# A change to a kernel

A Trainium2 kernel in raw Bass. Each change is traced through the code before it is run; then its result is given, and at the end why.

## The inputs

From the reference program:

~~~python
kernel_name = 'mk_adj_ffn_d1_adj_r2_f9a23a'
~~~

The reference program's inputs, by name, type and shape:

~~~text
x: float32 [64, 128, 128]
adj: int32 [128, 128]
L0_gnn_W: float32 [4, 128, 32]
L0_gnn_a: float32 [4, 64]
L0_ffn_Wr: float32 [128, 8]
L0_ffn_br: float32 [8]
L0_ffn_W1: float32 [8, 128, 256]
L0_ffn_b1: float32 [8, 256]
L0_ffn_W2: float32 [8, 256, 128]
L0_ffn_b2: float32 [8, 128]
L0_ffn_gamma: float32 [128]
L0_ffn_beta: float32 [128]
~~~

## The kernel

This version passes the check below. Parts that the changes do not touch are left out, as marked.

~~~python
from contextlib import ExitStack
import concourse.bass as bass
from concourse import mybir
F32 = mybir.dt.float32
BF16 = mybir.dt.bfloat16
U32 = mybir.dt.uint32
I32 = mybir.dt.int32
ALU = mybir.AluOpType
ACT = mybir.ActivationFunctionType
AX = mybir.AxisListType
P = 128
HEADS, HS = 4, 32
COLS = HS + 2
WHC = HEADS * COLS
PARTS = 3
GRP = 4
EPS = 1e-5
ALPHA = 0.2
MASK = -float(2 ** 53)
R_EI, R_HOT, R_EJ, R_MAX = 0, PARTS, PARTS + PARTS * HEADS, 2 * PARTS + PARTS * HEADS
def gat_moe_kernel(nc, x, adj, gat_w, gat_a, wr, br, w1, b1, w2, b2, gamma, beta,
                   ident_c, select_c, onehot_c, ej_dram, em_dram, id_dram, tw_dram, out):
    NB = x.shape[0]
    E, _, FF = w1.shape
    FC = FF // P
    GROUPS = NB // GRP
    HALF = NB // 2
    HCOLS = HALF * HEADS
    CAP = float(-(-NB * P * 5 // (4 * E)))
    SLOTW = FF + FC
    with ExitStack() as ctx:
        def sb(name, shape, dt=F32):
            return ctx.enter_context(nc.sbuf_tensor(name, shape, dt))
        def sem(name):
            return ctx.enter_context(nc.semaphore(name))
        X = sb("X", [P, NB * P])
        WH = sb("WH", [P, NB * WHC])
        ROWS = sb("ROWS", [P, NB * 512], BF16)
        LX = sb("LX", [P, NB * P], BF16)
        ident = sb("ident", [P, P])
        identb = sb("identb", [P, P], BF16)
        ident4 = sb("ident4", [P, 512], BF16)
        mask4 = sb("mask4", [P, 512], BF16)
        selects = sb("selects", [P, 3 * P], BF16)
        sel_ej, sel_max, sel_b2 = (selects[:, P * n:P * n + P] for n in range(3))
        wx = sb("wx", [P, WHC])
        stats = sb("stats", [P, 2, GRP * 6])
        mv = sb("mv", [P, 2, GRP * 2])
        rstd = sb("rstd", [P, 2, GRP])
        mv2 = sb("mv2", [P, NB * 2])
        rstd2 = sb("rstd2", [P, NB])
        neg_half = sb("neg_half", [P, GRP])
        slot_a = sb("slot_a", [P, 2, 512])
        slot_b = sb("slot_b", [P, 2, 512])
        mx = sb("mx", [P, NB * HEADS])
        parts = sb("parts", [P, 2 * PARTS, P], BF16)
# ... lines 57 to 66 left out
        zs = sb("zs", [P, 2, 512])
        zsum = sb("zsum", [P, NB])
        onehotf, selectf = lre[:, 0, :], lre[:, 1, 0:3 * P]
        abc, wa = dif[:, 0, 0:2 * P], dif[:, 1, 0:2 * P]
        onehot = prb[:, 0, 0:256].bitcast(BF16)
        adji, maskf = hexp[:, 0, 0:P].bitcast(I32), hexp[:, 1, 0:P]
        table_at = 0
        def table(words, rows=NB * 3 // 4):
# ... lines 75 to 93 left out
        ones = sb("ones", [P, P])
        ids = sb("ids", [1, 2 * NB], U32)
        wtok = sb("wtok", [P, 2 * NB])
        PS = ctx.enter_context(nc.psum_tensor("PS", [P, 8, 512], F32))
        ld_x = [sem("ld_x0"), sem("ld_x1")]
        ld_c, ld_adj, ld_w, ld_f = sem("ld_c"), sem("ld_adj"), sem("ld_w"), sem("ld_f")
        setup_done = sem("setup_done")
        zeroed, hot_cast, hot_laid = sem("zeroed"), sem("hot_cast"), sem("hot_laid")
        consts, chain, wx_ready, ones_set = sem("consts"), sem("chain"), sem("wx_ready"), sem("ones_set")
        b1_turned, b1_laid = sem("b1_turned"), sem("b1_laid")
        b2_parts, b2_zero, b2_laid = sem("b2_parts"), sem("b2_zero"), sem("b2_laid")
        a_stats, a_mv, a_rstd = sem("a_stats"), sem("a_mv"), sem("a_rstd")
        a_xn, a_xnT, a_xT, a_wh, a_kept = sem("a_xn"), sem("a_xnT"), sem("a_xT"), sem("a_wh"), sem("a_kept")
        s_parts, s_turned, s_kept = sem("s_parts"), sem("s_turned"), sem("s_kept")
        ej_out, ej_rows, em_out, em_rows = sem("ej_out"), sem("ej_rows"), sem("em_out"), sem("em_rows")
        t_ps, t_mx = sem("t_ps"), sem("t_mx")
        x_ps, x_mp, x_l, x_d, x_p, x_av = (sem(f"x_{n}") for n in ("ps", "mp", "l", "d", "p", "av"))
        x_rec, x_hn, x_hm, x_he, x_el, x_x1 = (sem(f"x_{n}") for n in ("rec", "hn", "hm", "he", "el", "x1"))
        x_st, x_mv, x_kmv, x_keep, x_rs, x_z, x_zt, x_ze, x_zm = (
            sem(f"x_{n}") for n in ("st", "mv", "kmv", "keep", "rs", "z", "zt", "ze", "zm"))
        r_mm, r_sub, r_exp, r_top, r_dram, r_load = (sem(f"r_{n}") for n in ("mm", "sub", "exp", "top", "dram", "load"))
        f_w, f_h, f_g, f_p, f_z, f_r1, f_r, f_st = (
            sem(f"f_{n}") for n in ("w", "h", "g", "p", "z", "r1", "r", "st"))
        f_mv, f_rs, f_y, f_xb, f_o = (sem(f"f_{n}") for n in ("mv", "rs", "y", "xb", "o"))
        stored = [sem("stored0"), sem("stored1")]
        ln_x = X[:, :]
        def wait(eng, s, n):
            if isinstance(n, int) and n <= 0:
                return
            eng.wait_ge(s, n)
        def wait_apart(eng, s, n):
            if not isinstance(n, int):
                eng.reg_alu(counts[eng], n - 1, 1, ALU.add)
                n = counts[eng]
                eng.wait_ge(setup_done, 1)
                eng.wait_ge(setup_done, 1)
            wait(eng, s, n)
        def groups(eng, step, lo, hi, peel, drain):
            for n in range(lo, lo + peel):
                step(n, n % 2)
            with eng.Fori((lo + peel) // 2, hi // 2) as i:
                for q in range(2):
                    step(i * 2 + q, q)
            for n in range(hi, hi + drain):
                step(n, n % 2)
        def due(n, lo=0, hi=GROUPS):
            return not isinstance(n, int) or lo <= n < hi
        def at(n, width, count=1):
            return bass.ds(n * width, width * count)
        def batches(tile, b, count=GRP):
            return tile[:, at(b, P, count)]
# ... lines 145 to 149 left out
        def y_of(q, k, j):
            return PS[:, 4 + 2 * q + k // 2, ((k % 2) * 2 + j) * P:((k % 2) * 2 + j + 1) * P]
        def hid(k):
            return prb[:, k, :] if k < 2 else hexp[:, k - 2, :]
# ... lines 154 to 157 left out
        block = ctx.enter_context(nc.Block())
        @block.sync
        def _(sp):
            for c in range(2):
                b = c * HALF
                sp.dma_start(ln_x[:, b * P:(b + HALF) * P].rearrange("p (b f) -> p b f", f=P),
                             x[b:b + HALF].rearrange("b p f -> p b f")).then_inc(ld_x[c], 16)
                if c == 0:
                    sp.dma_start(wx[:, :].rearrange("p (h c) -> p h c", c=COLS)[:, :, 0:HS],
                                 gat_w.rearrange("h f d -> f h d")).then_inc(ld_w, 16)
                    sp.dma_start(abc[:, :], gat_a.rearrange("h d -> (h d)").partition_broadcast(P)).then_inc(ld_w, 16)
                    sp.dma_start(ident[:, :], ident_c).then_inc(ld_c, 16)
                    sp.dma_start(selectf[:, :], select_c).then_inc(ld_c, 16)
                    sp.dma_start(onehotf[:, :], onehot_c).then_inc(ld_c, 16)
                    sp.dma_start(adji[:, :], adj).then_inc(ld_adj, 16)
            sp.wait_ge(hot_cast, 1)
            sp.wait_ge(zeroed, 2)
            hot = onehot[R_HOT:R_EJ, :].unsqueeze(1).to_broadcast([R_EJ - R_HOT, NB, 512])
            sp.dma_start(ROWS[R_HOT:R_EJ, :].rearrange("p (b c) -> p b c", c=512), hot).then_inc(hot_laid, 16)
            for c in range(2):
                rows = slice(c * HCOLS, (c + 1) * HCOLS)
                sp.wait_ge(s_kept, c + 1)
                sp.dma_start(ej_dram[:, rows, :].rearrange("p r t -> r p t"), partsT[:, 0:PARTS, :]).then_inc(ej_out, 16)
                sp.wait_ge(ej_out, 16 * (c + 1))
                sp.dma_start(ROWS[R_EJ:R_MAX, c * HALF * 512:(c + 1) * HALF * 512],
                             ej_dram[:, rows, :].rearrange("p r t -> p (r t)")).then_inc(ej_rows, 16)
                for p in range(PARTS):
                    r0 = R_HOT + HEADS * p
                    sp.dma_start(LX[r0:r0 + HEADS, c * HALF * P:(c + 1) * HALF * P].rearrange("h (b t) -> h b t", t=P),
                                 ej_dram[p, rows, :].rearrange("(b h) t -> h b t", h=HEADS)).then_inc(ej_rows, 16)
            for c in range(2):
                rows = slice(c * HCOLS, (c + 1) * HCOLS)
                cols = slice(c * HALF * 512, (c + 1) * HALF * 512)
# ... lines 191 to 193 left out
                for k, r0 in ((0, R_EI), (1, R_MAX)):
                    sp.dma_start(ROWS[r0:r0 + PARTS, cols],
                                 em_dram[PARTS * k:PARTS * k + PARTS, rows, :].rearrange("p r t -> p (r t)")
                                 ).then_inc(em_rows, 16)
            sp.wait_ge(x_mp, NB * 3 // 4)
            sp.dma_start(b2f[:, :], b2.rearrange("e d -> (e d)").partition_broadcast(1)).then_inc(ld_f, 16)
            sp.dma_start(b1rows[:, :], b1.rearrange("e (c p) -> (e c) p", p=P)).then_inc(ld_f, 16)
            sp.dma_start(wrt[:, :], wr).then_inc(ld_f, 16)
# ... lines 202 to 226 left out
        def _(pool):
            as3 = lambda v: v.rearrange("p (b f) -> p b f", f=P)
            def inverse_std(n, q, done):
                nc.gpsimd.tensor_scalar(rstd[:, q, :], mv[:, q, 1:2 * GRP:2], EPS, None, ALU.add).then_inc(done, 1)
                wait(pool, done, 2 * n + 1)
                nc.gpsimd.tensor_tensor(rstd[:, q, :], rstd[:, q, :], neg_half[:, :], ALU.pow).then_inc(done, 1)
            def normalise(n, dst, mean, inv, done):
                wide = lambda v: v.unsqueeze(2).to_broadcast([P, GRP, P])
                nc.gpsimd.tensor_tensor(as3(dst), as3(batches(X, n * GRP)), wide(mean), ALU.subtract).then_inc(done, 1)
                wait_apart(pool, done, 2 * n + 1)
                nc.gpsimd.tensor_tensor(as3(dst), as3(dst), wide(inv), ALU.mult).then_inc(done, 1)
            rows32 = ROWS[:, :].bitcast(U32)
            nc.gpsimd.memset(neg_half[:, :], -0.5).then_inc(setup_done, 1)
            pool.wait_ge(setup_done, 1)
            nc.gpsimd.memset(rows32[:, NB * 128:], 0).then_inc(zeroed, 1)
            def a_step(n, q):
                wait_apart(pool, a_mv, GRP * (n + 1))
                inverse_std(n, q, a_rstd)
                wait(pool, a_rstd, 2 * (n + 1))
                wait_apart(pool, a_xnT, n - 1)
                normalise(n, slot_a[:, q, :], mv[:, q, 0:2 * GRP:2], rstd[:, q, :], a_xn)
            groups(pool, a_step, 0, GROUPS, 2, 0)
            def x_step(n, q):
                if due(n - 2):
                    g = n - 2
                    wait_apart(pool, x_el, g + 1)
                    nc.gpsimd.tensor_tensor(batches(X, g * GRP), batches(X, g * GRP), elu[:, q, :],
                                            ALU.add).then_inc(x_x1, 1)
                    wait_apart(pool, x_mv, GRP * (g + 1))
                    inverse_std(g, q, x_rs)
                    wait(pool, x_rs, 2 * (g + 1))
                    wait_apart(pool, x_zt, g - 1)
                    normalise(g, zs[:, q, :], mv[:, q, 0:2 * GRP:2], rstd[:, q, :], x_z)
                    nc.gpsimd.tensor_copy(rstd2[:, at(g, GRP)], rstd[:, q, :]).then_inc(x_keep, 1)
# ... lines 261 to 277 left out
        def _(dve):
            linked = [0]
            def link(ins):
                linked[0] += 1
                ins.then_inc(chain, 1)
                dve.wait_ge(chain, linked[0])
            rows32 = ROWS[:, :].bitcast(U32)
            nc.vector.memset(LX[:, :].bitcast(U32), 0).then_inc(ones_set, 1)
            dve.wait_ge(ones_set, 1)
            nc.vector.memset(LX[0:PARTS, :], 1.0).then_inc(ones_set, 1)
            nc.vector.memset(rows32[:, 0:NB * 128], 0).then_inc(zeroed, 1)
            nc.vector.memset(ones[:, :], 1.0).then_inc(ones_set, 1)
            dve.wait_ge(ld_c, 48)
            nc.vector.tensor_copy(identb[:, :], ident[:, :]).then_inc(consts, 1)
            nc.vector.tensor_copy(ident4[:, :].rearrange("p (r c) -> p r c", c=P),
# ... lines 293 to 307 left out
            def group_stats(n, q, source, done, done_mv, read, used, uses):
                wait(dve, read, GRP * (n - 1))
                for k in range(GRP):
                    nc.vector.bn_stats(stats[:, q, 6 * k:6 * k + 6], source(k)).then_inc(done, 1)
                wait(dve, done, GRP * (n + 1))
                wait_apart(dve, used, uses)
                for k in range(GRP):
                    nc.vector.bn_aggr(mv[:, q, 2 * k:2 * k + 2], stats[:, q, 6 * k:6 * k + 6]).then_inc(done_mv, 1)
            def a_step(n, q):
                if isinstance(n, int) and n == 0:
                    dve.wait_ge(ld_x[0], 16)
                    dve.wait_ge(ld_x[1], 16)
                group_stats(n, q, lambda k: batches(X, n * GRP + k, 1), a_stats, a_mv, a_mv, a_xn, 2 * (n - 1))
            groups(dve, a_step, 0, GROUPS, 2, 0)
            def split(values, first):
                v3 = lambda v: v.rearrange("p (n o) -> p n o", o=1)
                link(nc.vector.tensor_copy(v3(parts[:, first, :]), values))
                link(nc.vector.tensor_tensor(v3(res1[:, :]), values, v3(parts[:, first, :]), ALU.subtract))
                link(nc.vector.tensor_copy(parts[:, first + 1, :], res1[:, :]))
                nc.vector.tensor_tensor(parts[:, first + 2, :], res1[:, :], parts[:, first + 1, :],
                                        ALU.subtract).then_inc(s_parts, 1)
            for c in range(2):
                dve.wait_ge(a_kept, GROUPS * (c + 1))
                if c:
                    dve.wait_ge(s_turned, c)
# ... lines 333 to 337 left out
                nc.vector.tensor_copy(partsT[:, 0:PARTS, :].rearrange("p a b -> p (a b)"),
                                      PS[:, 7, 0:PARTS * P // 2].bitcast(BF16)).then_inc(s_kept, 1)
                link(nc.vector.memset(ej, 1.0))
            def t_step(n, q):
                for k in range(GRP):
                    b = n * GRP + k
                    wait(dve, t_ps, b + 1)
                    nc.vector.tensor_reduce(mx[:, at(b, HEADS)], PS[:, k, :].rearrange("p (h j) -> p h j", j=P),
                                            AX.X, ALU.max).then_inc(t_mx, 1)
            groups(dve, t_step, 0, GROUPS, 2, 0)
            for c in range(2):
                dve.wait_ge(t_mx, NB)
                dve.wait_ge(s_turned, 2 + c)
                s3 = lambda v: v.rearrange("p (n o) -> p n o", o=1)
                mc = mx[:, c * HCOLS:(c + 1) * HCOLS]
# ... lines 353 to 355 left out
                link(nc.vector.scalar_tensor_tensor(lr, top, 1 / ALPHA, top, ALU.mult, ALU.max))
                link(nc.vector.scalar_tensor_tensor(rmax, mc, MASK / 2, lr, ALU.is_ge, ALU.mult))
                link(nc.vector.tensor_scalar(low, mc, MASK / 2, -MASK, ALU.is_lt, ALU.mult))
                link(nc.vector.tensor_tensor(s3(eir), s3(low), ei, ALU.add))
                split(s3(eir), 0)
                dve.wait_ge(s_parts, 2 + 2 * c + 1)
                split(s3(rmax), PARTS)
                dve.wait_ge(s_turned, 2 + c + 1)
                dve.wait_ge(ej_out if c == 0 else em_out, 32 if c == 0 else 16)
                nc.vector.tensor_copy(partsT[:, :, :].rearrange("p a b -> p (a b)"),
                                      PS[:, 7, 0:PARTS * P].bitcast(BF16)).then_inc(s_kept, 1)
            def pair(u, half, g, q):
                bank = 4 + half
                avp = PS[:, bank, 0:2 * HEADS * (HS + 1)].rearrange("p (n c) -> p n c", c=HS + 1)
                wait(dve, x_av, 2 * u + 2)
                if not isinstance(u, int) or u >= 2:
                    wait(dve, x_hn, u - 1)
                nc.vector.reciprocal(rec[:, half, :].rearrange("p (n o) -> p n o", o=1), avp[:, :, HS:HS + 1]).then_inc(x_rec, 1)
                wait(dve, x_rec, u + 1)
                if half == 0:
                    wait(dve, x_el, g - 1)
                nc.vector.tensor_tensor(
                    slot_a[:, q, half * 256:half * 256 + 256].rearrange("p (n d) -> p n d", d=HS), avp[:, :, 0:HS],
                    rec[:, half, :].unsqueeze(2).to_broadcast([P, 2 * HEADS, HS]), ALU.mult).then_inc(x_hn, 1)
            def x_step(n, q):
                for k in range(GRP):
                    b = n * GRP + k
                    if due(n):
                        wait(dve, x_l, b + 1)
                        wait(dve, x_mp, b + 1)
                        wait(dve, x_p, b - 1)
                        nc.vector.tensor_tensor(dif[:, k % 2, :], lre[:, k % 2, :], PS[:, 2 + k % 2, :],
                                                ALU.add).then_inc(x_d, 1)
                    if k == 0 and due(n - 1):
                        pair(2 * n - 2, 0, n - 1, 1 - q)
                    if k == 0 and due(n - 2):
                        g = n - 2
                        wait(dve, x_he, g + 1)
                        wait(dve, x_x1, g - 1)
                        nc.vector.scalar_tensor_tensor(elu[:, q, :], hexp[:, q, :], -1.0, slot_a[:, q, :],
                                                       ALU.add, ALU.max).then_inc(x_el, 1)
                    if k == 1 and due(n - 4):
                        g = n - 4
                        wait(dve, x_ze, g + 1)
                        zt = WH[:, at(g, GRP * WHC)].rearrange("p (b c) -> p b c", c=WHC)[:, :, 0:P]
                        nc.vector.tensor_reduce(zsum[:, at(g, GRP)], zt, AX.X, ALU.add).then_inc(x_zm, 1)
                    if k == 2 and due(n - 1):
                        pair(2 * n - 1, 1, n - 1, 1 - q)
                        wait(dve, x_hn, 2 * n)
                        wait(dve, x_he, n - 2)
                        nc.vector.tensor_scalar(slot_b[:, 1 - q, :], slot_a[:, 1 - q, :], 0.0, None,
                                                ALU.min).then_inc(x_hm, 1)
                    if k == 3 and due(n - 2):
                        g = n - 2
                        wait(dve, x_x1, g + 1)
                        group_stats(g, q, lambda j: batches(X, g * GRP + j, 1), x_st, x_mv, x_mv, x_keep, g - 1)
                        wait(dve, x_mv, GRP * (g + 1))
                        nc.vector.tensor_copy(mv2[:, at(g, 2 * GRP)], mv[:, q, :]).then_inc(x_kmv, 1)
# ... lines 414 to 498 left out
            groups(dve, f_step, 0, GROUPS, 4, 2)
        @block.scalar
        def _(act):
            nc.scalar.preload_act_table(ACT.Exp)
            def a_step(n, q):
                if due(n):
                    wait(act, a_xnT, n + 1)
                    wait(act, a_wh, n - 1)
                    nc.scalar.activation(slot_b[:, q, :], PS[:, q, :], ACT.Identity).then_inc(a_xT, 1)
                if due(n - 1):
                    g, r = n - 1, 1 - q
                    wait(act, a_wh, g + 1)
                    for j in range(2):
                        nc.scalar.activation(WH[:, at(g * 2 + j, 2 * WHC)], PS[:, 2 + 2 * r + j, 0:2 * WHC],
                                             ACT.Identity).then_inc(a_kept, 1)
            groups(act, a_step, 0, GROUPS, 2, 1)
            def x_step(n, q):
                for k in range(GRP):
                    b = n * GRP + k
                    if due(n):
                        wait(act, x_ps, b + 1)
                        wait(act, x_d, b - 1)
                        nc.scalar.activation(lre[:, k % 2, :], PS[:, k % 2, :], ACT.Relu,
                                             scale=1 / ALPHA - 1).then_inc(x_l, 1)
                    if not isinstance(b, int) or 1 <= b <= NB:
                        wait(act, x_d, b)
                        wait(act, x_av, b - 2)
                        nc.scalar.activation(prb[:, (k + 1) % 2, :], dif[:, (k + 1) % 2, :], ACT.Exp,
                                             scale=ALPHA).then_inc(x_p, 1)
                    if k == 3 and due(n - 1):
                        wait(act, x_hm, n)
                        wait(act, x_el, n - 2)
                        nc.scalar.activation(hexp[:, 1 - q, :], slot_b[:, 1 - q, :], ACT.Exp).then_inc(x_he, 1)
                    if k == 3 and due(n - 3):
                        g, r = n - 3, 1 - q
                        wait(act, x_zt, g + 1)
                        zt = WH[:, at(g, GRP * WHC)].rearrange("p (b c) -> p b c", c=WHC)[:, :, 0:P]
                        nc.scalar.activation(zt, PS[:, 6 + r, :].rearrange("p (b f) -> p b f", f=P),
                                             ACT.Identity).then_inc(x_ze, 1)
# ... lines 538 to 567 left out
        def _(pe):
            pe.wait_ge(ld_c, 48)
            pe.wait_ge(wx_ready, 2)
            def a_step(n, q):
                if due(n):
                    wait(pe, a_xn, 2 * (n + 1))
                    wait(pe, a_xT, n - 1)
                    for k in range(GRP):
                        last = nc.tensor.transpose(PS[:, q, k * P:k * P + P], slot_a[:, q, k * P:k * P + P], ident[:, :])
                    last.then_inc(a_xnT, 1)
                if due(n - 1):
                    g, r = n - 1, 1 - q
                    wait(pe, a_xT, g + 1)
                    wait(pe, a_kept, 2 * (g - 1))
                    for k in range(GRP):
                        last = nc.tensor.matmul(PS[:, 2 + 2 * r + k // 2, (k % 2) * WHC:(k % 2 + 1) * WHC],
                                                slot_b[:, r, k * P:k * P + P], wx[:, :], start=True, stop=True)
                    last.then_inc(a_wh, 1)
            groups(pe, a_step, 0, GROUPS, 2, 1)
            def turn(count):
                psb = PS[:, 7, :].bitcast(BF16)
                for p in range(count):
                    last = nc.tensor.transpose(psb[:, p * P:p * P + P], parts[:, p, :], identb[:, :])
                last.then_inc(s_turned, 1)
            pe.wait_ge(consts, 4)
            for c in range(2):
                pe.wait_ge(s_parts, c + 1)
                wait(pe, s_kept, c)
                turn(PARTS)
            pe.wait_ge(hot_laid, 16)
            pe.wait_ge(ej_rows, 16 * 8)
            def t_step(n, q):
                for k in range(GRP):
                    b = n * GRP + k
                    wait(pe, t_mx, b - 3)
                    if isinstance(b, int) and b < GRP:
                        pe.wait_ge(a_kept, 2 * GROUPS)
                    nc.tensor.matmul(PS[:, k, :], identb[:, :], mask4[:, :], start=True, stop=False)
                    nc.tensor.matmul(PS[:, k, :], sel_ej, ROWS[:, at(b, 512)], start=False, stop=True).then_inc(t_ps, 1)
            groups(pe, t_step, 0, GROUPS, 2, 0)
            for c in range(2):
                pe.wait_ge(s_parts, 2 + 2 * (c + 1))
                pe.wait_ge(s_kept, 2 + c)
                turn(2 * PARTS)
            pe.wait_ge(s_kept, 4)
            pe.wait_ge(em_rows, 16 * 4)
            pe.wait_ge(ones_set, 3)
            pe.wait_ge(t_mx, NB)
            def attend(b, k, half, bank):
                wait(pe, x_p, b + 1)
                for h in range(HEADS):
                    o = half * HEADS * (HS + 1) + h * (HS + 1)
                    v = WH[:, bass.ds(b * WHC + h * COLS, HS + 1)]
                    last = nc.tensor.matmul(PS[:, bank, o:o + HS + 1], prb[:, k % 2, h * P:h * P + P], v,
                                            start=True, stop=True)
                last.then_inc(x_av, 1)
            def x_step(n, q):
                for k in range(GRP):
                    b = n * GRP + k
                    if due(n):
                        wait(pe, x_l, b - 1)
                        nc.tensor.matmul(PS[:, k % 2, :], mask4[:, 0:P], ident4[:, :], start=True, stop=False)
                        nc.tensor.matmul(PS[:, k % 2, :], LX[:, at(b, P)], ROWS[:, at(b, 512)],
                                         start=False, stop=True).then_inc(x_ps, 1)
                        wait(pe, x_d, b - 1)
                        nc.tensor.matmul(PS[:, 2 + k % 2, :], mask4[:, 0:P], ident4[:, :], start=True, stop=False)
                        nc.tensor.matmul(PS[:, 2 + k % 2, :], LX[:, at(b, P)], ROWS[:, at(b, 512)], start=False, stop=False)
                        nc.tensor.matmul(PS[:, 2 + k % 2, :], sel_max, ROWS[:, at(b, 512)],
                                         start=False, stop=True).then_inc(x_mp, 1)
                    if not isinstance(b, int) or 2 <= b < NB + 2:
                        if k < 2:
                            if k == 0:
                                wait(pe, x_hn, 2 * n - 2)
                            attend(b - 2, k, k % 2, 5)
                        else:
                            if k == 2:
                                wait(pe, x_hn, 2 * n - 1)
                            attend(b - 2, k, k % 2, 4)
                if due(n - 3):
                    g, r = n - 3, 1 - q
                    wait(pe, x_z, 2 * (g + 1))
                    wait(pe, x_ze, g - 1)
                    for k in range(GRP):
                        last = nc.tensor.transpose(PS[:, 6 + r, k * P:k * P + P], zs[:, r, k * P:k * P + P], ident[:, :])
                    last.then_inc(x_zt, 1)
            groups(pe, x_step, 0, GROUPS, 4, 4)
            pe.wait_ge(x_d, NB)
            pe.wait_ge(ld_f, 16 * (7 + FC))
# ... lines 656 to 659 left out
            nc.tensor.matmul(PS[0:NB, 1, 0:E], ones[0:NB, 0:NB], rt[:, 2, :], start=True, stop=True).then_inc(r_mm, 1)
            pe.wait_ge(r_load, 32)
            pe.wait_ge(b2_laid, 16)
            def f_step(n, q):
                for k in range(GRP):
                    if due(n):
                        b = n * GRP + k
# ... lines 667 to 693 left out
def constants(heads, parts):
    import numpy as np
    select = np.zeros((P, 3 * P), np.float32)
    select[R_EJ:R_EJ + parts, 0:P] = 1
    select[R_MAX:R_MAX + parts, P:2 * P] = -1
    select[0:parts, 2 * P:3 * P] = 1
    onehot = np.zeros((P, heads * P), np.float32)
    for p in range(parts):
        for h in range(heads):
            onehot[R_HOT + heads * p + h, h * P:(h + 1) * P] = 1
    return {"c_ident": np.eye(P, dtype=np.float32), "c_select": select, "c_onehot": onehot}
_INS = ["x", "adj", "L0_gnn_W", "L0_gnn_a", "L0_ffn_Wr", "L0_ffn_br", "L0_ffn_W1", "L0_ffn_b1", "L0_ffn_W2",
        "L0_ffn_b2", "L0_ffn_gamma", "L0_ffn_beta"]
def kernel(**inputs):
# ... lines 708 to 713 left out
    for name in _INS:
        a = _np.ascontiguousarray(inputs[name])
        arrays[f"in_{name}"] = a
        args.append(nc.dram_tensor(f"in_{name}", a.shape, _mybir.dt.from_np(a.dtype), kind="ExternalInput").ap())
    for name, a in constants(HEADS, PARTS).items():
        arrays[name] = a
        args.append(nc.dram_tensor(name, a.shape, _mybir.dt.from_np(a.dtype), kind="ExternalInput").ap())
    nb = inputs["x"].shape[0]
    for name, shape, dt in (("ej_dram", (PARTS, nb * HEADS, P), BF16), ("em_dram", (2 * PARTS, nb * HEADS, P), BF16),
                            ("id_dram", (nb, 2), U32), ("tw_dram", (nb, 2), F32)):
        args.append(nc.dram_tensor(name, shape, dt, kind="Internal").ap())
    args.append(nc.dram_tensor("out_0", (nb, P, P), F32, kind="ExternalOutput").ap())
# ... lines 726 to 729 left out
~~~

## The check

Each version is built for the chip and then run in the instruction-level simulator with its race detector on. The run must end, and the outputs must be finite and agree with the reference within bounds. A version can fail by a data race, a semaphore race, a deadlock, NaN or inf, wrong values, a read of memory that it has not written, or a refusal by the build. The simulator fills memory that was never written with NaN and refuses most reads of bytes that still belong to an earlier tile.

## Change 1, to the kernel above

~~~diff
--- before.py
+++ after.py
@@ -17,7 +17,7 @@
 EPS = 1e-5
 ALPHA = 0.2
 MASK = -float(2 ** 53)
-R_EI, R_HOT, R_EJ, R_MAX = 0, PARTS, PARTS + PARTS * HEADS, 2 * PARTS + PARTS * HEADS
+R_EJ, R_EI, R_HOT, R_MAX = 0, PARTS, 2 * PARTS, 2 * PARTS + PARTS * HEADS
 def gat_moe_kernel(nc, x, adj, gat_w, gat_a, wr, br, w1, b1, w2, b2, gamma, beta,
                    ident_c, select_c, onehot_c, ej_dram, em_dram, id_dram, tw_dram, out):
     NB = x.shape[0]
@@ -25,9 +25,11 @@
     FC = FF // P
     GROUPS = NB // GRP
     HALF = NB // 2
+    HG = GROUPS // 2
     HCOLS = HALF * HEADS
     CAP = float(-(-NB * P * 5 // (4 * E)))
     SLOTW = FF + FC
+    X_LOADS = ((0, 2 * GRP), (2 * GRP, HALF), (HALF, NB))
     with ExitStack() as ctx:
         def sb(name, shape, dt=F32):
             return ctx.enter_context(nc.sbuf_tensor(name, shape, dt))
@@ -50,6 +52,7 @@
         mv2 = sb("mv2", [P, NB * 2])
         rstd2 = sb("rstd2", [P, NB])
         neg_half = sb("neg_half", [P, GRP])
+        zero = sb("zero", [P, 1])
         slot_a = sb("slot_a", [P, 2, 512])
         slot_b = sb("slot_b", [P, 2, 512])
         mx = sb("mx", [P, NB * HEADS])
@@ -95,15 +98,17 @@
         ids = sb("ids", [1, 2 * NB], U32)
         wtok = sb("wtok", [P, 2 * NB])
         PS = ctx.enter_context(nc.psum_tensor("PS", [P, 8, 512], F32))
-        ld_x = [sem("ld_x0"), sem("ld_x1")]
+        ld_x = [sem(f"ld_x{n}") for n in range(len(X_LOADS))]
         ld_c, ld_adj, ld_w, ld_f = sem("ld_c"), sem("ld_adj"), sem("ld_w"), sem("ld_f")
         setup_done = sem("setup_done")
         zeroed, hot_cast, hot_laid = sem("zeroed"), sem("hot_cast"), sem("hot_laid")
         consts, chain, wx_ready, ones_set = sem("consts"), sem("chain"), sem("wx_ready"), sem("ones_set")
+        lx_zeroed, zero_set = sem("lx_zeroed"), sem("zero_set")
         b1_turned, b1_laid = sem("b1_turned"), sem("b1_laid")
         b2_parts, b2_zero, b2_laid = sem("b2_parts"), sem("b2_zero"), sem("b2_laid")
         a_stats, a_mv, a_rstd = sem("a_stats"), sem("a_mv"), sem("a_rstd")
-        a_xn, a_xnT, a_xT, a_wh, a_kept = sem("a_xn"), sem("a_xnT"), sem("a_xT"), sem("a_wh"), sem("a_kept")
+        a_xn_v, a_xn_p = sem("a_xn_v"), sem("a_xn_p")
+        a_xnT, a_xT, a_wh, a_kept = sem("a_xnT"), sem("a_xT"), sem("a_wh"), sem("a_kept")
         s_parts, s_turned, s_kept = sem("s_parts"), sem("s_turned"), sem("s_kept")
         ej_out, ej_rows, em_out, em_rows = sem("ej_out"), sem("ej_rows"), sem("em_out"), sem("em_rows")
         t_ps, t_mx = sem("t_ps"), sem("t_mx")
@@ -116,7 +121,8 @@
             sem(f"f_{n}") for n in ("w", "h", "g", "p", "z", "r1", "r", "st"))
         f_mv, f_rs, f_y, f_xb, f_o = (sem(f"f_{n}") for n in ("mv", "rs", "y", "xb", "o"))
         stored = [sem("stored0"), sem("stored1")]
-        ln_x = X[:, :]
+        ZSUM = 2 * HEADS * (HS + 1)
+        VB = GRP // 2
         def wait(eng, s, n):
             if isinstance(n, int) and n <= 0:
                 return
@@ -128,9 +134,11 @@
                 eng.wait_ge(setup_done, 1)
                 eng.wait_ge(setup_done, 1)
             wait(eng, s, n)
-        def groups(eng, step, lo, hi, peel, drain):
+        def groups(eng, step, lo, hi, peel, drain, between=None):
             for n in range(lo, lo + peel):
                 step(n, n % 2)
+            if between:
+                between()
             with eng.Fori((lo + peel) // 2, hi // 2) as i:
                 for q in range(2):
                     step(i * 2 + q, q)
@@ -158,28 +166,22 @@
         block = ctx.enter_context(nc.Block())
         @block.sync
         def _(sp):
-            for c in range(2):
-                b = c * HALF
-                sp.dma_start(ln_x[:, b * P:(b + HALF) * P].rearrange("p (b f) -> p b f", f=P),
-                             x[b:b + HALF].rearrange("b p f -> p b f")).then_inc(ld_x[c], 16)
-                if c == 0:
-                    sp.dma_start(wx[:, :].rearrange("p (h c) -> p h c", c=COLS)[:, :, 0:HS],
-                                 gat_w.rearrange("h f d -> f h d")).then_inc(ld_w, 16)
-                    sp.dma_start(abc[:, :], gat_a.rearrange("h d -> (h d)").partition_broadcast(P)).then_inc(ld_w, 16)
-                    sp.dma_start(ident[:, :], ident_c).then_inc(ld_c, 16)
-                    sp.dma_start(selectf[:, :], select_c).then_inc(ld_c, 16)
-                    sp.dma_start(onehotf[:, :], onehot_c).then_inc(ld_c, 16)
-                    sp.dma_start(adji[:, :], adj).then_inc(ld_adj, 16)
+            for c, (b, e) in enumerate(X_LOADS):
+                sp.dma_start(X[:, b * P:e * P].rearrange("p (b f) -> p b f", f=P),
+                             x[b:e].rearrange("b p f -> p b f")).then_inc(ld_x[c], 16)
             sp.wait_ge(hot_cast, 1)
             sp.wait_ge(zeroed, 2)
-            hot = onehot[R_HOT:R_EJ, :].unsqueeze(1).to_broadcast([R_EJ - R_HOT, NB, 512])
-            sp.dma_start(ROWS[R_HOT:R_EJ, :].rearrange("p (b c) -> p b c", c=512), hot).then_inc(hot_laid, 16)
+            hot = onehot[R_HOT:R_MAX, :].unsqueeze(1).to_broadcast([R_MAX - R_HOT, NB, 512])
+            sp.dma_start(ROWS[R_HOT:R_MAX, :].rearrange("p (b c) -> p b c", c=512), hot).then_inc(hot_laid, 16)
+            sp.wait_ge(lx_zeroed, 1)
+            one = onehot[R_EI:R_HOT, 0:P].unsqueeze(1).to_broadcast([PARTS, NB, P])
+            sp.dma_start(LX[R_EI:R_HOT, :].rearrange("p (b c) -> p b c", c=P), one).then_inc(hot_laid, 16)
             for c in range(2):
                 rows = slice(c * HCOLS, (c + 1) * HCOLS)
                 sp.wait_ge(s_kept, c + 1)
                 sp.dma_start(ej_dram[:, rows, :].rearrange("p r t -> r p t"), partsT[:, 0:PARTS, :]).then_inc(ej_out, 16)
                 sp.wait_ge(ej_out, 16 * (c + 1))
-                sp.dma_start(ROWS[R_EJ:R_MAX, c * HALF * 512:(c + 1) * HALF * 512],
+                sp.dma_start(ROWS[R_EJ:R_EI, c * HALF * 512:(c + 1) * HALF * 512],
                              ej_dram[:, rows, :].rearrange("p r t -> p (r t)")).then_inc(ej_rows, 16)
                 for p in range(PARTS):
                     r0 = R_HOT + HEADS * p
@@ -230,21 +232,24 @@
                 nc.gpsimd.tensor_scalar(rstd[:, q, :], mv[:, q, 1:2 * GRP:2], EPS, None, ALU.add).then_inc(done, 1)
                 wait(pool, done, 2 * n + 1)
                 nc.gpsimd.tensor_tensor(rstd[:, q, :], rstd[:, q, :], neg_half[:, :], ALU.pow).then_inc(done, 1)
-            def normalise(n, dst, mean, inv, done):
-                wide = lambda v: v.unsqueeze(2).to_broadcast([P, GRP, P])
-                nc.gpsimd.tensor_tensor(as3(dst), as3(batches(X, n * GRP)), wide(mean), ALU.subtract).then_inc(done, 1)
+            def normalise(n, dst, mean, inv, done, first=0):
+                wide = lambda v: v.unsqueeze(2).to_broadcast([P, GRP - first, P])
+                nc.gpsimd.tensor_tensor(as3(dst), as3(batches(X, n * GRP + first, GRP - first)), wide(mean),
+                                        ALU.subtract).then_inc(done, 1)
                 wait_apart(pool, done, 2 * n + 1)
                 nc.gpsimd.tensor_tensor(as3(dst), as3(dst), wide(inv), ALU.mult).then_inc(done, 1)
             rows32 = ROWS[:, :].bitcast(U32)
             nc.gpsimd.memset(neg_half[:, :], -0.5).then_inc(setup_done, 1)
+            nc.gpsimd.memset(zero[:, :], 0.0).then_inc(zero_set, 1)
             pool.wait_ge(setup_done, 1)
             nc.gpsimd.memset(rows32[:, NB * 128:], 0).then_inc(zeroed, 1)
             def a_step(n, q):
+                wait(pool, a_xn_v, VB * (n - 1))
                 wait_apart(pool, a_mv, GRP * (n + 1))
                 inverse_std(n, q, a_rstd)
                 wait(pool, a_rstd, 2 * (n + 1))
                 wait_apart(pool, a_xnT, n - 1)
-                normalise(n, slot_a[:, q, :], mv[:, q, 0:2 * GRP:2], rstd[:, q, :], a_xn)
+                normalise(n, slot_a[:, q, VB * P:], mv[:, q, 2 * VB:2 * GRP:2], rstd[:, q, VB:], a_xn_p, VB)
             groups(pool, a_step, 0, GROUPS, 2, 0)
             def x_step(n, q):
                 if due(n - 2):
@@ -281,11 +286,7 @@
                 linked[0] += 1
                 ins.then_inc(chain, 1)
                 dve.wait_ge(chain, linked[0])
-            rows32 = ROWS[:, :].bitcast(U32)
-            nc.vector.memset(LX[:, :].bitcast(U32), 0).then_inc(ones_set, 1)
-            dve.wait_ge(ones_set, 1)
-            nc.vector.memset(LX[0:PARTS, :], 1.0).then_inc(ones_set, 1)
-            nc.vector.memset(rows32[:, 0:NB * 128], 0).then_inc(zeroed, 1)
+            nc.vector.memset(LX[:, :].bitcast(U32), 0).then_inc(lx_zeroed, 1)
             nc.vector.memset(ones[:, :], 1.0).then_inc(ones_set, 1)
             dve.wait_ge(ld_c, 48)
             nc.vector.tensor_copy(identb[:, :], ident[:, :]).then_inc(consts, 1)
@@ -314,11 +315,18 @@
                 for k in range(GRP):
                     nc.vector.bn_aggr(mv[:, q, 2 * k:2 * k + 2], stats[:, q, 6 * k:6 * k + 6]).then_inc(done_mv, 1)
             def a_step(n, q):
-                if isinstance(n, int) and n == 0:
-                    dve.wait_ge(ld_x[0], 16)
-                    dve.wait_ge(ld_x[1], 16)
-                group_stats(n, q, lambda k: batches(X, n * GRP + k, 1), a_stats, a_mv, a_mv, a_xn, 2 * (n - 1))
-            groups(dve, a_step, 0, GROUPS, 2, 0)
+                for c, (b, _) in enumerate(X_LOADS):
+                    if isinstance(n, int) and n * GRP == b:
+                        dve.wait_ge(ld_x[c], 16)
+                if due(n):
+                    group_stats(n, q, lambda k: batches(X, n * GRP + k, 1), a_stats, a_mv, a_mv, a_xn_p, 2 * (n - 1))
+                if due(n - 1):
+                    wait(dve, a_xnT, n - 2)
+                    wait_apart(dve, a_rstd, 2 * n)
+                    for k in range(VB):
+                        nc.vector.tensor_scalar(slot_a[:, 1 - q, k * P:k * P + P], batches(X, (n - 1) * GRP + k, 1),
+                                                mv[:, 1 - q, 2 * k:2 * k + 1], rstd[:, 1 - q, k:k + 1], ALU.subtract,
+                                                ALU.mult).then_inc(a_xn_v, 1)
             def split(values, first):
                 v3 = lambda v: v.rearrange("p (n o) -> p n o", o=1)
                 link(nc.vector.tensor_copy(v3(parts[:, first, :]), values))
@@ -326,7 +334,7 @@
                 link(nc.vector.tensor_copy(parts[:, first + 1, :], res1[:, :]))
                 nc.vector.tensor_tensor(parts[:, first + 2, :], res1[:, :], parts[:, first + 1, :],
                                         ALU.subtract).then_inc(s_parts, 1)
-            for c in range(2):
+            def ej_parts(c):
                 dve.wait_ge(a_kept, GROUPS * (c + 1))
                 if c:
                     dve.wait_ge(s_turned, c)
@@ -338,15 +346,17 @@
                 nc.vector.tensor_copy(partsT[:, 0:PARTS, :].rearrange("p a b -> p (a b)"),
                                       PS[:, 7, 0:PARTS * P // 2].bitcast(BF16)).then_inc(s_kept, 1)
                 link(nc.vector.memset(ej, 1.0))
+            groups(dve, a_step, 0, HG, 4, 0)
+            groups(dve, a_step, HG, GROUPS, 4, 1, between=lambda: ej_parts(0))
+            ej_parts(1)
             def t_step(n, q):
                 for k in range(GRP):
                     b = n * GRP + k
                     wait(dve, t_ps, b + 1)
                     nc.vector.tensor_reduce(mx[:, at(b, HEADS)], PS[:, k, :].rearrange("p (h j) -> p h j", j=P),
                                             AX.X, ALU.max).then_inc(t_mx, 1)
-            groups(dve, t_step, 0, GROUPS, 2, 0)
-            for c in range(2):
-                dve.wait_ge(t_mx, NB)
+            def em_parts(c):
+                dve.wait_ge(t_mx, HALF * (c + 1))
                 dve.wait_ge(s_turned, 2 + c)
                 s3 = lambda v: v.rearrange("p (n o) -> p n o", o=1)
                 mc = mx[:, c * HCOLS:(c + 1) * HCOLS]
@@ -356,18 +366,29 @@
                 link(nc.vector.scalar_tensor_tensor(lr, top, 1 / ALPHA, top, ALU.mult, ALU.max))
                 link(nc.vector.scalar_tensor_tensor(rmax, mc, MASK / 2, lr, ALU.is_ge, ALU.mult))
                 link(nc.vector.tensor_scalar(low, mc, MASK / 2, -MASK, ALU.is_lt, ALU.mult))
+                link(nc.vector.scalar_tensor_tensor(rmax, low, 1 / ALPHA - 1, rmax, ALU.mult, ALU.add))
                 link(nc.vector.tensor_tensor(s3(eir), s3(low), ei, ALU.add))
                 split(s3(eir), 0)
                 dve.wait_ge(s_parts, 2 + 2 * c + 1)
                 split(s3(rmax), PARTS)
+            def em_keep(c):
                 dve.wait_ge(s_turned, 2 + c + 1)
                 dve.wait_ge(ej_out if c == 0 else em_out, 32 if c == 0 else 16)
                 nc.vector.tensor_copy(partsT[:, :, :].rearrange("p a b -> p (a b)"),
                                       PS[:, 7, 0:PARTS * P].bitcast(BF16)).then_inc(s_kept, 1)
+            groups(dve, t_step, 0, HG, 2, 0)
+            em_parts(0)
+            groups(dve, t_step, HG, GROUPS, 2, 0, between=lambda: em_keep(0))
+            em_parts(1)
+            em_keep(1)
+            def keep_sums(g):
+                nc.vector.tensor_copy(zsum[:, at(g, GRP)], PS[:, 4, ZSUM:ZSUM + GRP]).then_inc(x_zm, 1)
             def pair(u, half, g, q):
                 bank = 4 + half
                 avp = PS[:, bank, 0:2 * HEADS * (HS + 1)].rearrange("p (n c) -> p n c", c=HS + 1)
                 wait(dve, x_av, 2 * u + 2)
+                if half == 0 and due(g - 3):
+                    keep_sums(g - 3)
                 if not isinstance(u, int) or u >= 2:
                     wait(dve, x_hn, u - 1)
                 nc.vector.reciprocal(rec[:, half, :].rearrange("p (n o) -> p n o", o=1), avp[:, :, HS:HS + 1]).then_inc(x_rec, 1)
@@ -386,19 +407,18 @@
                         wait(dve, x_p, b - 1)
                         nc.vector.tensor_tensor(dif[:, k % 2, :], lre[:, k % 2, :], PS[:, 2 + k % 2, :],
                                                 ALU.add).then_inc(x_d, 1)
+                    if k == 0 and due(n - 4):
+                        wait(dve, x_zt, n - 3)
                     if k == 0 and due(n - 1):
                         pair(2 * n - 2, 0, n - 1, 1 - q)
+                    elif k == 0 and due(n - 4):
+                        keep_sums(n - 4)
                     if k == 0 and due(n - 2):
                         g = n - 2
                         wait(dve, x_he, g + 1)
                         wait(dve, x_x1, g - 1)
                         nc.vector.scalar_tensor_tensor(elu[:, q, :], hexp[:, q, :], -1.0, slot_a[:, q, :],
                                                        ALU.add, ALU.max).then_inc(x_el, 1)
-                    if k == 1 and due(n - 4):
-                        g = n - 4
-                        wait(dve, x_ze, g + 1)
-                        zt = WH[:, at(g, GRP * WHC)].rearrange("p (b c) -> p b c", c=WHC)[:, :, 0:P]
-                        nc.vector.tensor_reduce(zsum[:, at(g, GRP)], zt, AX.X, ALU.add).then_inc(x_zm, 1)
                     if k == 2 and due(n - 1):
                         pair(2 * n - 1, 1, n - 1, 1 - q)
                         wait(dve, x_hn, 2 * n)
@@ -499,7 +519,17 @@
             groups(dve, f_step, 0, GROUPS, 4, 2)
         @block.scalar
         def _(act):
+            act.dma_start(adji[:, :], adj).then_inc(ld_adj, 16)
+            act.dma_start(ident[:, :], ident_c).then_inc(ld_c, 16)
+            act.dma_start(wx[:, :].rearrange("p (h c) -> p h c", c=COLS)[:, :, 0:HS],
+                          gat_w.rearrange("h f d -> f h d")).then_inc(ld_w, 16)
+            act.dma_start(abc[:, :], gat_a.rearrange("h d -> (h d)").partition_broadcast(P)).then_inc(ld_w, 16)
+            act.dma_start(selectf[:, :], select_c).then_inc(ld_c, 16)
+            act.dma_start(onehotf[:, :], onehot_c).then_inc(ld_c, 16)
             nc.scalar.preload_act_table(ACT.Exp)
+            act.wait_ge(zero_set, 1)
+            nc.scalar.activation(ROWS[:, 0:NB * 256].bitcast(F32), zero[:, :].to_broadcast([P, NB * 128]),
+                                 ACT.Identity).then_inc(zeroed, 1)
             def a_step(n, q):
                 if due(n):
                     wait(act, a_xnT, n + 1)
@@ -570,7 +600,8 @@
             pe.wait_ge(wx_ready, 2)
             def a_step(n, q):
                 if due(n):
-                    wait(pe, a_xn, 2 * (n + 1))
+                    wait(pe, a_xn_v, VB * (n + 1))
+                    wait(pe, a_xn_p, 2 * (n + 1))
                     wait(pe, a_xT, n - 1)
                     for k in range(GRP):
                         last = nc.tensor.transpose(PS[:, q, k * P:k * P + P], slot_a[:, q, k * P:k * P + P], ident[:, :])
@@ -583,35 +614,35 @@
                         last = nc.tensor.matmul(PS[:, 2 + 2 * r + k // 2, (k % 2) * WHC:(k % 2 + 1) * WHC],
                                                 slot_b[:, r, k * P:k * P + P], wx[:, :], start=True, stop=True)
                     last.then_inc(a_wh, 1)
-            groups(pe, a_step, 0, GROUPS, 2, 1)
-            def turn(count):
+            def turn(count, parts_due, kept_due):
+                pe.wait_ge(s_parts, parts_due)
+                wait(pe, s_kept, kept_due)
                 psb = PS[:, 7, :].bitcast(BF16)
                 for p in range(count):
                     last = nc.tensor.transpose(psb[:, p * P:p * P + P], parts[:, p, :], identb[:, :])
                 last.then_inc(s_turned, 1)
+            groups(pe, a_step, 0, HG, 2, 0)
             pe.wait_ge(consts, 4)
-            for c in range(2):
-                pe.wait_ge(s_parts, c + 1)
-                wait(pe, s_kept, c)
-                turn(PARTS)
-            pe.wait_ge(hot_laid, 16)
-            pe.wait_ge(ej_rows, 16 * 8)
+            groups(pe, a_step, HG, GROUPS, 2, 1, between=lambda: turn(PARTS, 1, 0))
+            turn(PARTS, 2, 1)
             def t_step(n, q):
+                if isinstance(n, int) and n == 0:
+                    pe.wait_ge(a_kept, 2 * GROUPS)
+                if isinstance(n, int) and n % HG == 0:
+                    pe.wait_ge(ej_rows, 16 * 4 * (n // HG + 1))
                 for k in range(GRP):
                     b = n * GRP + k
                     wait(pe, t_mx, b - 3)
-                    if isinstance(b, int) and b < GRP:
-                        pe.wait_ge(a_kept, 2 * GROUPS)
                     nc.tensor.matmul(PS[:, k, :], identb[:, :], mask4[:, :], start=True, stop=False)
-                    nc.tensor.matmul(PS[:, k, :], sel_ej, ROWS[:, at(b, 512)], start=False, stop=True).then_inc(t_ps, 1)
-            groups(pe, t_step, 0, GROUPS, 2, 0)
-            for c in range(2):
-                pe.wait_ge(s_parts, 2 + 2 * (c + 1))
-                pe.wait_ge(s_kept, 2 + c)
-                turn(2 * PARTS)
+                    nc.tensor.matmul(PS[:, k, :], sel_ej[0:PARTS, :], ROWS[0:PARTS, at(b, 512)],
+                                     start=False, stop=True).then_inc(t_ps, 1)
+            groups(pe, t_step, 0, HG, 2, 0)
+            groups(pe, t_step, HG, GROUPS, 2, 0, between=lambda: turn(2 * PARTS, 4, 2))
+            turn(2 * PARTS, 6, 3)
             pe.wait_ge(s_kept, 4)
-            pe.wait_ge(em_rows, 16 * 4)
-            pe.wait_ge(ones_set, 3)
+            pe.wait_ge(em_rows, 16 * 2)
+            pe.wait_ge(hot_laid, 32)
+            pe.wait_ge(ones_set, 1)
             pe.wait_ge(t_mx, NB)
             def attend(b, k, half, bank):
                 wait(pe, x_p, b + 1)
@@ -621,35 +652,39 @@
                     last = nc.tensor.matmul(PS[:, bank, o:o + HS + 1], prb[:, k % 2, h * P:h * P + P], v,
                                             start=True, stop=True)
                 last.then_inc(x_av, 1)
+            def turn_z(g, r):
+                wait(pe, x_z, 2 * (g + 1))
+                wait(pe, x_ze, g - 1)
+                wait(pe, x_zm, g)
+                for k in range(GRP):
+                    nc.tensor.matmul(PS[:, 4, ZSUM + k:ZSUM + k + 1], zs[:, r, k * P:k * P + P], ones[:, 0:1],
+                                     start=True, stop=True)
+                for k in range(GRP):
+                    last = nc.tensor.transpose(PS[:, 6 + r, k * P:k * P + P], zs[:, r, k * P:k * P + P], ident[:, :])
+                last.then_inc(x_zt, 1)
             def x_step(n, q):
+                if isinstance(n, int) and n == 3:
+                    pe.wait_ge(em_rows, 16 * 4)
                 for k in range(GRP):
                     b = n * GRP + k
                     if due(n):
                         wait(pe, x_l, b - 1)
-                        nc.tensor.matmul(PS[:, k % 2, :], mask4[:, 0:P], ident4[:, :], start=True, stop=False)
                         nc.tensor.matmul(PS[:, k % 2, :], LX[:, at(b, P)], ROWS[:, at(b, 512)],
-                                         start=False, stop=True).then_inc(x_ps, 1)
+                                         start=True, stop=True).then_inc(x_ps, 1)
                         wait(pe, x_d, b - 1)
                         nc.tensor.matmul(PS[:, 2 + k % 2, :], mask4[:, 0:P], ident4[:, :], start=True, stop=False)
                         nc.tensor.matmul(PS[:, 2 + k % 2, :], LX[:, at(b, P)], ROWS[:, at(b, 512)], start=False, stop=False)
                         nc.tensor.matmul(PS[:, 2 + k % 2, :], sel_max, ROWS[:, at(b, 512)],
                                          start=False, stop=True).then_inc(x_mp, 1)
                     if not isinstance(b, int) or 2 <= b < NB + 2:
-                        if k < 2:
-                            if k == 0:
-                                wait(pe, x_hn, 2 * n - 2)
-                            attend(b - 2, k, k % 2, 5)
-                        else:
-                            if k == 2:
-                                wait(pe, x_hn, 2 * n - 1)
-                            attend(b - 2, k, k % 2, 4)
-                if due(n - 3):
-                    g, r = n - 3, 1 - q
-                    wait(pe, x_z, 2 * (g + 1))
-                    wait(pe, x_ze, g - 1)
-                    for k in range(GRP):
-                        last = nc.tensor.transpose(PS[:, 6 + r, k * P:k * P + P], zs[:, r, k * P:k * P + P], ident[:, :])
-                    last.then_inc(x_zt, 1)
+                        if k == 0:
+                            wait(pe, x_hn, 2 * n - 2)
+                        if k == 2:
+                            wait(pe, x_hn, 2 * n - 1)
+                    if k == 2 and due(n - 3):
+                        turn_z(n - 3, 1 - q)
+                    if not isinstance(b, int) or 2 <= b < NB + 2:
+                        attend(b - 2, k, k % 2, 5 if k < 2 else 4)
             groups(pe, x_step, 0, GROUPS, 4, 4)
             pe.wait_ge(x_d, NB)
             pe.wait_ge(ld_f, 16 * (7 + FC))
@@ -660,6 +695,7 @@
             nc.tensor.matmul(PS[0:NB, 1, 0:E], ones[0:NB, 0:NB], rt[:, 2, :], start=True, stop=True).then_inc(r_mm, 1)
             pe.wait_ge(r_load, 32)
             pe.wait_ge(b2_laid, 16)
+            pe.wait_ge(x_ze, GROUPS)
             def f_step(n, q):
                 for k in range(GRP):
                     if due(n):
@@ -698,6 +734,7 @@
     select[R_MAX:R_MAX + parts, P:2 * P] = -1
     select[0:parts, 2 * P:3 * P] = 1
     onehot = np.zeros((P, heads * P), np.float32)
+    onehot[R_EI:R_EI + parts] = 1
     for p in range(parts):
         for h in range(heads):
             onehot[R_HOT + heads * p + h, h * P:(h + 1) * P] = 1
~~~

### Trace

1. Hunks in diff order.
- Rows become R_EJ 0–2, R_EI 3–5, R_HOT 6–17, R_MAX 18–20.
- `HG`, `X_LOADS`, a `zero` tile and new semaphores are added. `ld_x` grows to three semaphores, and `a_xn` splits into `a_xn_v` and `a_xn_p`.
- `groups` gains `between`.
- Sync queue: x arrives in three loads, the constants move to the ACT queue, and a DMA lays ones into LX rows 3–5.
- Pool normalises only the last two batches of a group. DVE normalises the first two.
- ACT zeroes the first half of ROWS.
- The DVE phases are split by half: `ej_parts`, `em_parts`, `em_keep`. `rmax` gains a term.
- `zsum` now comes from PE matmuls into bank 4, columns 264–267, read by `keep_sums`.
- PE: `turn` takes its waits as arguments, `t_step` uses three rows, `ej_rows` and `em_rows` get partial waits, `turn_z` is added, and the first mask matmul goes.
- `onehot` rows 3–5 become 1.

2. Row layout. Do the products keep their meaning? For scores, LX rows 3–5 are 1 against ei in ROWS 3–5, and LX rows 6–17 hold ej against the one-hot rows. LX rows 0–2 and 18–20 are zero. `sel_ej[0:PARTS, :]` takes rows 0–2, where `select[R_EJ:...]` is 1, and both operands start at partition 0. The b2 selector uses rows 0–2 as before. The layout is consistent.

3. Zeroing. ACT writes `ROWS[:, 0:NB * 256].bitcast(F32)`, which is NB*128 words. Pool writes words NB*128 onward. Sync waits `zeroed` 2 before any row DMA, and the halves meet exactly. `zero` is written before `zero_set`, and ACT waits for it. LX is zeroed under `lx_zeroed`, which sync waits for before the ones DMA and, in queue order, before issuing the ej DMAs.

4. Phase a. slot_a columns 0–255 come from DVE and 256–511 from Pool. PE waits `a_xn_v` 2(n+1) and `a_xn_p` 2(n+1). DVE reuse of the slot for group n-1 waits `a_xnT` n-2, which covers group n-3. Could Pool overwrite rstd while DVE reads it? Pool waits `a_xn_v` VB*(n-1), so group n-2 is read. mv for group n is overwritten by DVE after its wait for `a_stats` GRP*(n+1), raised by bn_stats issued after group n-2's reads on DVE, with Pool's reads covered by `a_xn_p`. At n=2 `a_rstd` 4 is reached by Pool's step 1, so no cycle appears.

5. `turn` order. PE's first `turn(PARTS, 1, 0)` comes after its steps HG and HG+1. DVE's `ej_parts(0)` comes after four second-half steps, which wait `a_xn_p` and `a_xnT` no later than group HG+1. PE has issued those transposes by then. `a_kept` GROUPS needs first-half products, whose last group is finished in PE's step HG. This closes without deadlock.

6. Partial wait on `ej_rows`. Sync issues four DMAs per half, each adding 16 to the one semaphore. Formerly PE waited only for the total, `16 * 8`. Now n=0 waits 64 and n=HG waits 128. Can second-half increments help to meet 64? Sync's half 1 waits `s_kept` 2 and `ej_out` 32, then issues. It never waits for `ej_rows` 64. `s_kept` 2 follows `turn(PARTS, 2, 1)`, which precedes `t_step` on PE, so nothing makes half 1's issue follow PE's wait. Up to eight DMAs on one semaphore may therefore be issued before PE's wait for 64 has passed. The Trainium skill's page on DMA says completion is not FIFO per issuing engine, and that two DMAs in flight sharing one semaphore can satisfy a wait before the earlier one has landed. Being on one sync queue does not remove that. The wait is ambiguous, and PE's read of `ROWS[0:PARTS, ...]` hangs on it.

7. `em_rows` has the same form. PE passes `s_kept` 4 and then waits 32. Half 1's row DMAs are released after `s_kept` 4 and its `em_out` transfer (partly unseen), and no printed line makes SP wait for the first half's `em_rows` count before them. The other partial loads of this version, x, use one semaphore per load, so they do not share the defect. `hot_laid` 32 is a total.

8. Bank 4 in the steady loop. DVE in step n runs `keep_sums(n-4)` inside `pair(2n-2, 0, ...)`, then the reciprocal and multiply, giving `x_hn` 2n-1. PE step n, k=2 waits `x_hn` 2n-1 before `turn_z(n-3)` writes bank 4. It also waits `x_zm` n-3, the count after `keep_sums(n-4)`. That is ordered for a middle trip.

9. Bank 4 in the drain, n=GROUPS, k=2. Here b = NB+2, so `2 <= b < NB + 2` is false and `wait(pe, x_hn, 2 * n - 1)` is skipped. `due(n - 3)` is still true, so `turn_z(GROUPS-3)` writes bank 4. Its waits are `x_z`, `x_ze` and `x_zm` GROUPS-3.

`x_zm` GROUPS-3 fires in DVE step GROUPS, before that `pair` reads `avp` in bank 4 with reciprocal and tensor_tensor. `x_z` 2(GROUPS-2) rests on DVE step GROUPS-1, and the `x_p` NB seen by the preceding attend rests on `x_d` NB. None follows the last bank 4 reads. The columns differ (0–263 against 264–267), but the skill's PSUM page counts any same bank and quadrant access by two engines as a collision. This is a second fault.

10. Remaining places. `keep_sums` reads after `x_zt` n-3, which covers its matmuls. The extra `rmax` term is elementwise on tiles just linked by `chain`. `ones[:, 0:1]` is covered by `ones_set` 1. The later groups' router and expert lines are partly left out (f_step, experts).

11. Weighing. Two faults stand: shared DMA counts on `ej_rows` (and `em_rows`), and an unguarded bank 4 write in the drain. The first is met earlier, at the start of `t_step`, and is exactly a wait that different DMAs' increments can meet. The bank conflict comes much later. Should the detector treat one queue's DMAs as ordered, the bank 4 data race would be the next expected failure. A semaphore race is forecast.

Verdict before the run: it fails with a semaphore race (chance of passing: 14 in 100).

### Result

The version failed with a semaphore race.

~~~text
SemaphoreRace: SP (I-70) increments semaphore 135:ej_rows from 64 to 80 and is not ordered after PE (I-3588)'s wait for it >= 64, which can be met by SP (I-63) (incremented it to 16), SP (I-64) (incremented it to 32), SP (I-65) (incremented it to 48), SP (I-66) (incremented it to 64) and also by SP (I-64) (incremented it to 32), SP (I-65) (incremented it to 48), SP (I-66) (incremented it to 64) and this update: on hardware the wait may pass after either.
~~~

## Trying a fix

Step 6 found it: SP's I-70, the first second-half increment, can replace I-63's in PE's wait for `ej_rows` 64. Half 1's issue must follow half 0's completions. Step 7's `em_rows` and step 9's unguarded bank 4 write in the drain are mended too.

~~~diff
--- before.py
+++ after.py
@@ -182,4 +182,5 @@
                 sp.dma_start(ej_dram[:, rows, :].rearrange("p r t -> r p t"), partsT[:, 0:PARTS, :]).then_inc(ej_out, 16)
                 sp.wait_ge(ej_out, 16 * (c + 1))
+                wait(sp, ej_rows, 16 * 4 * c)
                 sp.dma_start(ROWS[R_EJ:R_EI, c * HALF * 512:(c + 1) * HALF * 512],
                              ej_dram[:, rows, :].rearrange("p r t -> p (r t)")).then_inc(ej_rows, 16)
@@ -194,4 +195,5 @@
                 sp.dma_start(em_dram[:, rows, :].rearrange("p r t -> r p t"), partsT[:, :, :]).then_inc(em_out, 16)
                 sp.wait_ge(em_out, 16 * (c + 1))
+                wait(sp, em_rows, 16 * 2 * c)
                 for k, r0 in ((0, R_EI), (1, R_MAX)):
                     sp.dma_start(ROWS[r0:r0 + PARTS, cols],
@@ -677,5 +679,5 @@
                         nc.tensor.matmul(PS[:, 2 + k % 2, :], sel_max, ROWS[:, at(b, 512)],
                                          start=False, stop=True).then_inc(x_mp, 1)
-                    if not isinstance(b, int) or 2 <= b < NB + 2:
+                    if not isinstance(b, int) or 2 <= b < NB + GRP:
                         if k == 0:
                             wait(pe, x_hn, 2 * n - 2)
~~~

Second-half increments now follow all the increments that PE's waits for 64 and 32 count. The SP waits need only DMAs already issued, so they cannot deadlock. In the drain PE waits for `x_hn` 2*GROUPS-1, which DVE reaches in step GROUPS without needing that `turn_z`; later drain steps add no wait. What remains is a hidden fault in the many reordered phases, chiefly where left-out router and expert lines reuse banks or tiles. Chance of passing: 77 in 100.

The patched version passed the check.

The pass confirms that the shared counts and the bank 4 order satisfy the check together. No hunk was run alone, so it does not prove that the `em_rows` wait or the wider `x_hn` bound was needed; the patched version was not run on a chip. The patch cures the fault. SP issues a second batch of row loads only after the first has landed. The partial waits on PE stay.

## Why change 1 failed

The rule comes from the message, and the Trainium skill's DMA page agrees: DMAs in flight that share a semaphore can meet a wait before the earlier one has landed. Before the change PE waited once, for the total `16 * 8`, so no increment was left over.

The trace in hindsight. Step 6 decided it. The result settles step 11's ranking for this run: the `ej_rows` wait is reported first.

Step 7 rests partly on left-out lines before the `em_rows` loads; that race is likely, not run by itself. The patched version orders those loads as well.

Step 9's second fault holds against the printed code, but no result tests it. Before the change PE's z transposes wrote banks 6 and 7, so the skipped `x_hn` wait did no harm there. In the patched version the bound `NB + GRP` lets PE wait for `x_hn` `2 * n - 1` at n = GROUPS, which covers the last reads of bank 4 that `pair` makes through `avp`; the later drain steps need no further wait for those. The later reads of bank 4 by `keep_sums`, all but the last, are guarded by `turn_z`'s wait for `x_zm`.

To carry over. When one wait for the total of several DMAs is split into partial waits, check whether later DMAs on that semaphore can be issued before the partial wait has passed. If they can, give each batch its own semaphore, waited for at its own total, or issue the next batch only after a wait for the full count of the batch before it.
